# A change to a kernel

A Trainium2 kernel in raw Bass. Each change is traced through the code before it is run; then its result is given, and at the end why.

## The inputs

From the reference program:

~~~python
kernel_name = 'mk_recurrent_d1_jaxref_r2_ae2d22'
~~~

The reference program's inputs, by name, type and shape:

~~~text
L0_attn_x: float32 [4, 1024, 1024]
L0_attn_wq: float32 [1024, 1024]
L0_attn_wk: float32 [256, 1024]
L0_attn_wv: float32 [256, 1024]
L0_attn_wo: float32 [1024, 1024]
L0_ffn_in_gamma: float32 [1024]
L0_ffn_in_beta: float32 [1024]
L0_ffn_agg_w: float32 [1024, 1024]
L0_ffn_agg_b: float32 [1024]
L0_ffn_pn_gamma: float32 [1024]
L0_ffn_pn_beta: float32 [1024]
L0_ffn_d1_w: float32 [1024, 4096]
L0_ffn_d1_b: float32 [4096]
L0_ffn_d2_w: float32 [4096, 1024]
L0_ffn_d2_b: float32 [1024]
L0_ffn_bc_w: float32 [1024, 1024]
L0_ffn_bc_b: float32 [1024]
L0_ffn_gate_w: float32 [1024, 1024]
L0_ffn_gate_b: float32 [1024]
L0_ffn_out_gamma: float32 [1024]
L0_ffn_out_beta: float32 [1024]
~~~

## The kernel

This version passes the check below. Parts that the changes do not touch are left out, as marked.

~~~python
from contextlib import ExitStack
import numpy as np
import concourse.bass as bass
from concourse import mybir
F32 = mybir.dt.float32
F32R = mybir.dt.float32r
BF16 = mybir.dt.bfloat16
ALU = mybir.AluOpType
ACT = mybir.ActivationFunctionType
AX = mybir.AxisListType
P = 128
B, T, D = 4, 1024, 1024
H, KV, HD = 32, 8, 32
REP = H // KV
FF = 4096
STEPS = 4
KT = D // P
NT = T // P
HALF = T // 2
# ... lines 20 to 22 left out
CH = FF // D
# ... lines 24 to 26 left out
def f32(ap):
    return ap.bitcast(F32)
# ... lines 29 to 103 left out
def build_kernel(nc, x, wqT, wkT, wvT, woT, in_g, in_b, agg_w, agg_b, pn_g, pn_b, d1_w, d1_b, d2_w, d2_b,
# ... lines 105 to 107 left out
    xt_d = dram("xt_scratch", (B, 2, P, KT, T), F32)
# ... lines 109 to 112 left out
    with ExitStack() as outer:
# ... lines 114 to 120 left out
        project_phase(nc, x, wqT, wkT, wvT, rope_c, rope_s, xt_d, q_d, k_d, v_d,
                      ident, ident16, mask_q, mask_k, mhalf)
        bcast = osb("bcast", [P, B, D], F32)
        attention_phase(nc, x, in_g, in_b, agg_w, agg_b, pn_g, pn_b, d1_w, d1_b, d2_w, d2_b, bc_b, pick,
                        q_d, k_d, v_d, y_d, ident, ident16, mask_q, mask_k, mhalf, bcast)
        output_phase(nc, x, woT, gate_w, gate_b, out_g, out_b, xt_d, y_d, mhalf, bcast, out)
def project_phase(nc, x, wqT, wkT, wvT, rope_c, rope_s, xt_d, q_d, k_d, v_d,
# ... lines 128 to 130 left out
    QK = PAIRS * 256
    WN = QK + 256 + KV * HD
    with ExitStack() as ctx:
        def sb(name, shape, dt):
            return ctx.enter_context(nc.sbuf_tensor(name, shape, dt))
        def ps(name, shape, dt):
            return ctx.enter_context(nc.psum_tensor(name, shape, dt))
        def sem(name):
            return ctx.enter_context(nc.semaphore(name))
        w1 = sb("w1", [P, KT, WN], F32R)
        w2 = sb("w2", [P, KT, WN], F32R)
        xin = sb("xin", [P, 4, D], F32)
# ... lines 143 to 156 left out
        w_in, w1_done, w2_done = [sem(f"p_w_in{i}") for i in range(4)], sem("p_w1"), sem("p_w2")
# ... lines 158 to 169 left out
        wst = [(rtf[:, 0:QK], rtf[:, QK:WN]), (csf[:, 0:QK], csf[:, QK:WN]),
               (r1f, vof[:, 0:WN - QK]), (r2f, vof[:, WN - QK:2 * (WN - QK)])]
        NW = len(wst)
# ... lines 173 to 177 left out
        def _(sp):
            sp.dma_start(xin[:], x_block(0)).then_inc(x_in, 16)
            for k in range(KT):
                if k >= NW:
                    sp.wait_ge(w2_done, k - NW + 1)
                for src, place, c0, w in srcs:
                    sp.dma_start(wst[k % NW][place][:, c0:c0 + w], src[k * P:(k + 1) * P, :]).then_inc(w_in[k % NW], 16)
            sp.wait_ge(w2_done, KT)
# ... lines 186 to 189 left out
            def turn(b, final):
                for half in range(2):
                    n = 2 * b + half
                    sp.wait_ge(x2_done, KT * n + KT)
                    for p in range(2):
                        sp.dma_start(xt_d[bass.ds(b, 1), p, :, :, half * HALF:(half + 1) * HALF]
                                     .rearrange("a p k t -> (a p) k t"), f32(xt[p][half][:])).then_inc(xt_out[half], 16)
                    for q in range(NP):
                        sp.wait_ge(r2_done, NP * n + q + 2)
                        dst, blk = (q_d, b * PAIRS + q) if q < PAIRS else (k_d, b)
                        for part, r in enumerate((r1, r2)):
                            sp.dma_start(dst[bass.ds(blk, 1), part, :, :, half * HALF:(half + 1) * HALF]
# ... lines 202 to 208 left out
            with sp.Fori(0, B - 1) as b:
# ... lines 210 to 217 left out
        def _(pool):
# ... lines 219 to 235 left out
            def turn(b, final):
                for half in range(2):
# ... lines 238 to 240 left out
                    for q in range(NP):
                        pool.wait_ge(r1_done, NP * n + q + 1)
                        nc.gpsimd.tensor_tensor(r2[:], rt[:, 0:2, :], f32(r1[:]), ALU.subtract).then_inc(r2_done, 1)
            with pool.Fori(0, B - 1) as b:
# ... lines 245 to 247 left out
        def _(act):
            def round_x(m, par, k):
                act.wait_ge(tr_done, KT * m + k + 1)
                nc.scalar.activation(xt[0][par][:, k, :], tr[k % 2][:], ACT.Copy).then_inc(x1_done, 1)
            for k in range(KT):
                act.wait_ge(w_in[k % NW], 48 * (k // NW + 1))
                for place, (c0, c1) in enumerate(parts):
                    last = nc.scalar.activation(w1[:, k, c0:c1], wst[k % NW][place], ACT.Copy)
                last.then_inc(w1_done, 1)
                round_x(0, 0, k)
            def turn(b, final):
                for half in range(2):
                    n = 2 * b + half
                    for q in range(NP):
# ... lines 262 to 269 left out
                        nc.scalar.activation(r1[:], rt[:, 0:2, :], ACT.Copy).then_inc(r1_done, 1)
                    for t in range(4):
# ... lines 272 to 274 left out
                        nc.scalar.activation(vo[:, :, t, :], pv[t % 2][:, 0:KV * HD]
                                             .rearrange("p (g d) -> p g d", g=KV), ACT.Copy).then_inc(vo_done, 1)
                        for k in x_tiles(NP + t, final and half):
                            round_x(n + 1, 1 - half, k)
            with act.Fori(0, B - 1) as b:
# ... lines 280 to 282 left out
        def _(dve):
# ... lines 284 to 299 left out
            def normalise(m):
                dve.wait_ge(rstd_done, m + 1)
                for t in range(4):
                    nc.vector.tensor_scalar(xin[:, t, :], xin[:, t, :], mv[:, t, 0:1], rstd[:, t:t + 1],
                                            ALU.subtract, ALU.mult).then_inc(xn_done, 1)
            def rest_x(m, par, k):
                dve.wait_ge(x1_done, KT * m + k + 1)
                nc.vector.tensor_tensor(xt[1][par][:, k, :], tr[k % 2][:], f32(xt[0][par][:, k, :]),
                                        ALU.subtract).then_inc(x2_done, 1)
            statistics(0)
            normalise(0)
            for k in range(KT):
                dve.wait_ge(w1_done, k + 1)
                for place, (c0, c1) in enumerate(parts):
                    last = nc.vector.tensor_tensor(w2[:, k, c0:c1], wst[k % NW][place], f32(w1[:, k, c0:c1]), ALU.subtract)
                last.then_inc(w2_done, 1)
                rest_x(0, 0, k)
            dve.wait_ge(cs_in, 32)
            def turn(b, final):
                for half in range(2):
                    n = 2 * b + half
                    tok = slice(half * HALF, (half + 1) * HALF)
                    for q in range(NP):
# ... lines 323 to 326 left out
                        bank = eo[(half + q) % 2]
                        dve.wait_ge(pair_done, NP * n + q + 1)
                        dve.wait_ge(r2_done, NP * n + q + 1)
                        for o, e, s in ((0, 0, 0), (1, 0, 1), (2, 1, 1), (3, 1, 0)):
                            last = nc.vector.tensor_tensor(rt[:, o, :], bank[:, e, :], cs[:, s, tok], ALU.mult)
                        last.then_inc(mul_done, 1)
                        dve.wait_ge(mul_done, NP * n + q + 3)
                        nc.vector.tensor_tensor(rt[:, 0, :], rt[:, 0, :], rt[:, 2, :], ALU.subtract)
# ... lines 335 to 340 left out
            with dve.Fori(0, B - 1) as b:
# ... lines 342 to 344 left out
        def _(pe):
            def transpose_x(m, k, first=False):
                if k == 0:
                    pe.wait_ge(xn_done, 4 * m + 4)
                if not (first and k < 2):
# ... lines 350 to 353 left out
            def product(out, lhs, rhs):
                parts = [(0, 0), (0, 1), (1, 0)]
                for k in range(KT):
                    for a, c in parts:
                        last = nc.tensor.matmul(out, lhs[a](k), rhs[c](k), start=(k == 0 and (a, c) == (0, 0)),
                                                stop=(k == KT - 1 and (a, c) == (1, 0)))
                return last
            ws = (w1, w2)
            pe.wait_ge(const_ready, 8)
            for k in range(KT):
                transpose_x(0, k, first=True)
            pe.wait_ge(w2_done, KT)
            def turn(b, final):
                for half in range(2):
                    n = 2 * b + half
                    xs = [lambda k, p=p: xt[p][half][:, k, :] for p in range(2)]
                    pe.wait_ge(x2_done, KT * n + KT)
                    for q in range(NP):
                        bank = eo[(half + q) % 2]
                        pe.wait_ge(mul_done, NP * n + q + 1)
                        for e in range(2):
                            c0 = q * 256 + e * P
                            last = product(bank[:, e, :], [lambda k, w=w: w[:, k, c0:c0 + P] for w in ws], xs)
# ... lines 377 to 380 left out
                    for t in range(4):
                        pe.wait_ge(vo_done, 4 * n + t + 1)
                        last = product(pv[t % 2][:, 0:KV * HD],
                                       [lambda k, p=p: xt[p][half][:, k, t * P:(t + 1) * P] for p in range(2)],
                                       [lambda k, w=w: w[:, k, QK + 256:WN] for w in ws])
# ... lines 386 to 388 left out
            with pe.Fori(0, B - 1) as b:
# ... lines 390 to 394 left out
def attention_phase(nc, x, in_g, in_b, agg_w, agg_b, pn_g, pn_b, d1_w, d1_b, d2_w, d2_b, bc_b, pick,
                    q_d, k_d, v_d, y_d, ident, ident16, mask_q, mask_k, mhalf, bcast):
    QR = 3 * HD
    with ExitStack() as ctx:
        def sb(name, shape, dt):
            return ctx.enter_context(nc.sbuf_tensor(name, shape, dt))
        def ps(name, shape, dt):
            return ctx.enter_context(nc.psum_tensor(name, shape, dt))
        def sem(name):
            return ctx.enter_context(nc.semaphore(name))
# ... lines 405 to 417 left out
        wch = [sb(f"wch{i}", [P, 4, D], F32) for i in range(2)]
# ... lines 419 to 439 left out
        xl, gl, bl = (pr[0][0:B, r, 0:D] for r in range(3))
# ... lines 441 to 472 left out
        def turns(engine, turn):
            with engine.Fori(0, STEPS) as s:
                with engine.Fori(0, CH - 1) as c:
# ... lines 476 to 483 left out
        def _(sp):
# ... lines 485 to 492 left out
            def d1_chunk(c):
                return lambda r: d1_w[r:r + 256, bass.ds(c * D, D)]
            def d2_chunk(c):
                return lambda r: d2_w[bass.ds(c * D + r, 256), :]
            def load_q(half, par, blk):
                done = (q0_in, q1_in)[half][par]
                for p0, part in ((0, 0), (HD, 0), (2 * HD, 1)):
                    sp.dma_start(f32(qs[par][p0:p0 + HD, :, half * HALF:(half + 1) * HALF]),
                                 q_d[bass.ds(blk, 1), part].rearrange("a e (f g) t -> (a e f) g t", g=2 * REP)
                                 [:, par * REP:(par + 1) * REP, half * HALF:(half + 1) * HALF]).then_inc(done, 16)
            def load_k(par, m):
                for p0, np_, part in ((0, 2 * HD, slice(0, 2)), (2 * HD, HD, slice(0, 1))):
                    sp.dma_start(f32(ks[par][p0:p0 + np_]), k_d[bass.ds(m // KV, 1), part]
# ... lines 506 to 532 left out
            load_w(0, whole(d1_w[:, 0:D]))
            sp.wait_ge(tr_full, 4)
            load_w(1, whole(d1_w[:, 0:D]))
# ... lines 536 to 583 left out
        def _(pool):
# ... lines 585 to 587 left out
            nc.gpsimd.memset(onesd[:], 1.0 / D).then_inc(init, 1)
# ... lines 589 to 646 left out
        def _(act):
            def copy_burst(tu):
                act.wait_ge(tr_full, tu + 1)
                nc.scalar.activation(fsb[:], trp[:], ACT.Copy).then_inc(tr_free, 1)
            def max_rows(half, tu):
                act.wait_ge(tr_full, tu + 1)
                nc.scalar.activation(mt[half][:], trp[0:REP, :], ACT.Copy).then_inc(tr_free, 1)
            def copy_y(half, k, pieces):
                act.wait_ge(pv_done, pieces)
                act.wait_ge(y_out[half], 16 * k + 1)
                nc.scalar.activation(ys[half][:], yp[:], ACT.Copy).then_inc(ys_done, 1)
# ... lines 658 to 695 left out
            for b in range(B):
                act.wait_ge(pick_done, b + 1)
                nc.scalar.activation(bcast[:, b, :], mxp[b % 2][:], ACT.Copy).then_inc(bcast_done, 1)
        @block.vector
        def _(dve):
# ... lines 701 to 709 left out
            def layernorm_sum():
                nc.vector.tensor_reduce(s1[:], th[:].rearrange("p k r -> p r k"), AX.X, ALU.add).then_inc(ln_sum, 1)
            def layernorm_centre(tu, base):
                dve.wait_ge(tr_full, tu + 1)
                nc.vector.tensor_tensor(cen[:], th[:], rows(trp[:, 0:B]), ALU.subtract).then_inc(tr_free, 1)
                dve.wait_ge(tr_free, tu + 2)
                link(nc.vector.tensor_tensor(sq[:], cen[:], cen[:], ALU.mult), base)
                nc.vector.tensor_reduce(s2[:], sq[:].rearrange("p k r -> p r k"), AX.X, ALU.add).then_inc(ln_sum, 1)
# ... lines 718 to 734 left out
            def row_max(k, count, par):
                i, h, per = MX[k]
                dve.wait_ge(mx_done, count + 1)
# ... lines 738 to 747 left out
            def chunk_out(tu, base):
                dve.wait_ge(tr_full, tu + 1)
                v = trp[:].rearrange("p (c n k r) -> p n c r k", c=4, n=2, k=2)
                for nb in range(2):
                    last = nc.vector.tensor_reduce(fr[:, 4 * nb:4 * nb + 4, :], v[:, nb, :, 0:B, :], AX.X, ALU.add)
# ... lines 753 to 758 left out
            for k, eps in enumerate((EPS_X, EPS_F)):
# ... lines 760 to 765 left out
                link(nc.vector.tensor_scalar(xl, xl, lmv[:, 0:1], lrs[:], ALU.subtract, ALU.mult), 0)
# ... lines 767 to 793 left out
            def turn(s, c, par, use):
# ... lines 795 to 825 left out
                if par == 1:
                    assert links["n"] == LINKS_TURN + ("l0" in use) * LINKS_STEP, links["n"]
# ... lines 828 to 834 left out
        def _(pe):
            def scores_max(k, count, par, first=False):
                i, h0, per = MX[k]
                if not first:
                    pe.wait_ge(mx_free, count - 1)
                bank, step = mxp[k % 2], 2 * HALF // per
                for hh in range(per):
                    lhs = qs[par][0:QR, h0 + hh, i * P:(i + 1) * P]
                    w = [256, 256, 384, 512][i % 4]
                    if per == 1:
                        nc.tensor.matmul(bank[:, 0:512], lhs, ks[par][0:QR, 0:512], start=True, stop=True)
                        last = nc.tensor.matmul(bank[:, 512:512 + w], lhs, ks[par][0:QR, 512:512 + w], start=True, stop=True)
                    else:
                        last = nc.tensor.matmul(bank[:, hh * step:hh * step + w], lhs, ks[par][0:QR, 0:w], start=True, stop=True)
                last.then_inc(mx_done, 1)
            def scores(u, count, par):
                _, j, i = ST[u]
                pe.wait_ge(act_done, count - 1 + A0)
                bank = stp[u % 2][:].rearrange("p (h t) -> p h t", h=REP)
                last = nc.tensor.matmul(bank, ks[par][:, j * P:(j + 1) * P], qs[par][:, :, i * P:(i + 1) * P],
                                        start=True, stop=i != j)
                if i == j:
                    last = nc.tensor.matmul(bank, ident16[:], mask_k[:].unsqueeze(1).to_broadcast([P, REP, P]),
# ... lines 858 to 898 left out
            def mean(tu, v, count):
                fill(tu)
                pe.wait_ge(ln_sum, count)
# ... lines 902 to 910 left out
            for k in range(MX_LATE):
# ... lines 912 to 926 left out
                scores_max(k, k, 0, first=k < 2)
# ... lines 928 to 932 left out
            def turn(s, c, par, use):
# ... lines 934 to 936 left out
                for u in range(NST):
                    if u == 0:
                        pe.wait_ge(m_in[par], (it + 1) * 16)
                    if u == HALF_ST:
                        pe.wait_ge(m_in[2 + par], (it + 1) * 16)
                    scores(u, n * NST + u, par)
                    for e in PLAN[u]:
                        if e[0] == "pv":
                            _, half, j = e
                            if e[1:] in CARRIED:
                                pe.wait_ge(act_done, n * NST + A0)
                                values(half, j, 1 - par)
                                continue
                            pe.wait_ge(act_done, n * NST + LAST_UNIT[(half, j)] + 1 + A0)
                            if j == 0:
                                pe.wait_ge(ys_done, 2 * n + half + 2)
                            if (half, j) == (0, 0):
                                pe.wait_ge(v_in[par], (it + 1) * 16)
                            values(half, j, par)
                        elif e[0] == "ss":
                            if e[1] == 1:
                                pe.wait_ge(add_done, NADD * n + 4)
                            else:
                                pe.wait_ge(add0_done, 3 * n + 3)
                            prob_sums(e[1], tb + use[("ss", e[1])])
                        elif e[0] == "mx":
                            ahead = e[1] < MX_LATE
                            if e[1] == 0:
                                pe.wait_ge(k_in[1 - par], (it + 1 + par) * 32)
                                pe.wait_ge(q0_in[1 - par], (it + 1 + par) * 48)
                            if e[1] == MX_HALF:
                                pe.wait_ge(q1_in[1 - par], (it + 1 + par) * 48)
                            scores_max(e[1], (n + ahead) * NMX + e[1], 1 - par if ahead else par)
                        elif e[0] == "mt":
                            if e[1] == 1:
                                pe.wait_ge(mx_free, (n + 1) * NMX)
                                max_transpose(1, tb + use[e], par)
                            else:
                                pe.wait_ge(mx_free, (n + 1) * NMX + MX_HALF)
                                max_transpose(0, tb + use[e], 1 - par)
                        elif e[0] in ("fa", "fb"):
                            if e == ("fa", 0) and par == 0:
                                pe.wait_ge(t_done, s + 2)
                            elif e == ("fa", 0):
                                pe.wait_ge(h_done, it + 1)
                            burst(0 if e[0] == "fa" else 1, tb + use[e[0]], h_in if par else t_in,
                                  (n + 2) * 32, parts=e[1:])
                        elif e[0] == "ft":
                            burst_transpose(tb + use["ft"])
                        elif e[0] in ("l0", "l1") and e[0] in use:
                            k = int(e[0] == "l1")
                            mean(tb + use[e[0]], s2 if k else s1, (s + 1) * 2 + k + 1)
            turns(pe, turn)
            pe.wait_ge(act_done, GROUPS * NST + A0)
            values(1, 6, 1)
            values(1, 7, 1)
            pe.wait_ge(t_done, STEPS + 3)
            burst(0, LAST, h_in, (GROUPS + 2) * 32)
            burst(1, LAST + 1, h_in, (GROUPS + 2) * 32)
            pe.wait_ge(add_done, NADD * GROUPS + 4)
            prob_sums(1, LAST + 2)
            pe.wait_ge(mx_free, GROUPS * NMX + MX_LATE)
            pe.wait_ge(c_in, 16 * 13)
            pe.wait_ge(t_done, STEPS + 4)
            for b in range(B):
                if b >= 2:
                    pe.wait_ge(bcast_done, b - 1)
                for nb in range(2):
                    last = nc.tensor.matmul(mxp[b % 2][:, nb * HALF:(nb + 1) * HALF], picks[:, (2 * b + nb) * P:(2 * b + nb + 1) * P],
                                            fsb[:], start=True, stop=True)
                last.then_inc(pick_done, 1)
LINKS_TURN = 1
LINKS_STEP = 4
def output_phase(nc, x, woT, gate_w, gate_b, out_g, out_b, xt_d, y_d, mhalf, bcast, out):
    TILES = B * NT
    with ExitStack() as ctx:
        def sb(name, shape, dt):
            return ctx.enter_context(nc.sbuf_tensor(name, shape, dt))
        def ps(name, shape, dt):
            return ctx.enter_context(nc.psum_tensor(name, shape, dt))
        def sem(name):
            return ctx.enter_context(nc.semaphore(name))
        g1, g2 = (sb(f"g{i}", [P, KT, D], F32R) for i in (1, 2))
# ... lines 1020 to 1031 stand in the diff
        ve = sb("o_ve", [P, 1], F32)
        rstd = sb("o_rstd", [P, 2], F32)
        gp = [ps(f"gp{i}", [P, D], F32) for i in range(2)]
# ... lines 1035 to 1040 stand in the diff
        link_s, ve_done, rstd_done = sem("o_link"), sem("o_ve_done"), sem("o_rstd_done")
        gb_done, gate_done, z_done, sig_done, a_done, o_free = (
            sem(f"o_{i}") for i in ("gb", "gate", "z", "sig", "a", "o_free"))
        block = ctx.enter_context(nc.Block())
        pieces = [(gate_w, g1, g2, k) for k in range(KT)] + [(woT, o1, o2, k) for k in range(KT)]
        @block.sync
        def _(sp):
            def load_x(n):
# ... lines 1049 to 1068 stand in the diff
        @block.gpsimd
        def _(pool):
            def load_xa(nn):
                pool.sem_inc(issue, 1)
                for part in range(2):
                    nc.gpsimd.dma_start(xa[part][:], xt_d[bass.ds(nn // NT, 1), part, :, :, bass.ds((nn % NT) * P, P)]
                                        .rearrange("a p k t -> (a p) k t")).then_inc(xa_in, 16)
            def load_ya(nn):
                pool.sem_inc(issue, 1)
                nc.gpsimd.dma_start(yr[:], y_d[bass.ds(1 + (nn // NT) * KV, KV), :, bass.ds((nn % NT) * P, P)]
                                    .rearrange("g p t -> p g t")).then_inc(ya_in, 16)
            def power(n, k):
# ... lines 1081 to 1114 stand in the diff
                dve.sem_inc(w, v)
# ... lines 1116 to 1130 stand in the diff
                        ins.then_inc(link_s, 1)
                        dve.wait_ge(link_s, n * LINKS + count["n"])
                    def stats(src, eps, which):
                        for cc in range(2):
                            last = nc.vector.bn_stats(bst[:, cc, :], src[:, cc * 512:(cc + 1) * 512])
                        link(last)
                        dve.sem_inc(issue_v, 1)
                        link(nc.vector.bn_aggr(mv[:], bst[:].rearrange("p a b -> p (a b)")))
                        nc.vector.tensor_scalar(ve[:], mv[:, 1:2], eps, None, ALU.add).then_inc(ve_done, 1)
                        dve.wait_ge(rstd_done, 2 * n + which + 1)
                    dve.wait_ge(g_done, n + 1)
                    dve.wait_ge(out_done[par], m * 16 + 1)
                    nc.vector.tensor_tensor(A[:], gp[par][:], vecs[:, 0, :], ALU.add).then_inc(gb_done, 1)
                    dve.wait_ge(xs_in, 16 * (n + 1))
                    stats(X, EPS_X, 0)
                    dve.wait_ge(gate_done, n + 1)
                    link(nc.vector.tensor_scalar(A[:], X[:], mv[:, 0:1], rstd[:, 0:1], ALU.subtract, ALU.mult))
                    link(nc.vector.tensor_tensor(C[:], C[:], bcast[:, bass.ds(n // NT, 1), :]
                                                 .rearrange("p a d -> p (a d)"), ALU.mult))
                    link(nc.vector.tensor_tensor(A[:], A[:], C[:], ALU.add))
                    stats(A, EPS_F, 1)
                    link(nc.vector.tensor_scalar(A[:], A[:], mv[:, 0:1], rstd[:, 1:2], ALU.subtract, ALU.mult))
                    link(nc.vector.tensor_tensor(A[:], A[:], vecs[:, 1, :], ALU.mult))
                    nc.vector.tensor_tensor(A[:], A[:], vecs[:, 2, :], ALU.add).then_inc(z_done, 1)
                    dve.wait_ge(o_done, n + 1)
                    dve.wait_ge(z_done, n + 1)
                    dve.wait_ge(sig_done, n + 1)
                    link(nc.vector.tensor_tensor(A[:], A[:], C[:], ALU.mult))
# ... lines 1159 to 1193 stand in the diff
def columns(v):
    return np.ascontiguousarray(np.asarray(v).reshape(-1, P).T)
def rope_tables():
    theta = np.float32(1.0) / np.power(np.float32(10000.0), np.arange(0, HD, 2, dtype=np.float32) / np.float32(HD))
    freqs = np.arange(T, dtype=np.float32)[None, :] * theta.astype(np.float32)[:, None]
    return [np.ascontiguousarray(np.repeat(f(freqs).astype(np.float32), 8, axis=0)) for f in (np.cos, np.sin)]
def row_picks():
    pick = np.zeros((P, 2 * B, P), np.float32)
    for b in range(B):
        for nb in range(2):
            for kh in range(2):
                pick[32 * (2 * nb + kh) + b, 2 * b + nb] = 1.0
    return pick
def kernel(**inputs):
    import concourse.bacc as _bacc
    from concourse.bass_utils import run_bass_kernel_spmd as _run
    a = {k: np.asarray(v) for k, v in inputs.items()}
    f = {k.removeprefix("L0_ffn_").removeprefix("L0_attn_"): v for k, v in a.items()}
    rope_c, rope_s = rope_tables()
    row = lambda v: np.ascontiguousarray(v.reshape(1, -1))
    arrays = {
        "x": np.ascontiguousarray(f["x"].reshape(B * T, D)),
        "wqT": pair_rows(f["wq"], H), "wkT": pair_rows(f["wk"], KV),
        "wvT": np.ascontiguousarray(f["wv"].T), "woT": np.ascontiguousarray(f["wo"].T),
        "in_g": row(f["in_gamma"]), "in_b": row(f["in_beta"]),
        "agg_w": f["agg_w"], "agg_b": columns(f["agg_b"]),
        "pn_g": columns(f["pn_gamma"]), "pn_b": columns(f["pn_beta"]),
        "d1_w": np.concatenate([f["d1_w"], f["bc_w"]], axis=1),
        "d1_b": np.ascontiguousarray(f["d1_b"].reshape(CH, KT, P).transpose(0, 2, 1)),
        "d2_w": f["d2_w"], "d2_b": columns(f["d2_b"]), "bc_b": row(f["bc_b"]),
        "gate_w": f["gate_w"], "gate_b": row(f["gate_b"]), "out_g": row(f["out_gamma"]), "out_b": row(f["out_beta"]),
        "rope_c": rope_c, "rope_s": rope_s, "pick": row_picks().reshape(P, 2 * B * P),
    }
    nc = _bacc.Bacc("TRN2", target_bir_lowering=False, num_devices=1)
    named, aps = {}, {}
    for name, v in arrays.items():
        named[f"in_{name}"] = np.ascontiguousarray(v)
        aps[name] = nc.dram_tensor(f"in_{name}", v.shape, mybir.dt.from_np(v.dtype), kind="ExternalInput").ap()
    aps["out"] = nc.dram_tensor("out", (B * T, D), F32, kind="ExternalOutput").ap()
    build_kernel(nc, **aps)
    r = _run(nc, [named], core_ids=[0])
    return r.results[0]["out"].reshape(B, T, D)
~~~

## The check

Each version is built for the chip and then run in the instruction-level simulator with its race detector on. The run must end, and the outputs must be finite and agree with the reference within bounds. A version can fail by a data race, a semaphore race, a deadlock, NaN or inf, wrong values, a read of memory that it has not written, or a refusal by the build. The simulator fills memory that was never written with NaN and refuses most reads of bytes that still belong to an earlier tile.

## Change 1, to the kernel above

~~~diff
--- before.py
+++ after.py
@@ -1020,12 +1020,14 @@
         o1, o2 = (sb(f"o{i}", [P, KT, D], F32R) for i in (1, 2))
         xa = [sb(f"xa{i}", [P, KT, P], F32R) for i in range(2)]
         ya = [sb(f"ya{i}", [P, KT, P], F32R) for i in range(2)]
+        xb = [sb(f"xb{i}", [P, KT, P], F32R) for i in range(2)]
         yr = sb("yr", [P, KT, P], F32)
         xs = [sb(f"xs{i}", [P, D], F32) for i in range(2)]
         a = [sb(f"a{i}", [P, D], F32) for i in range(2)]
-        c = [sb(f"c{i}", [P, D], F32) for i in range(2)]
-        wst = a + c
+        c = sb("c", [P, D], F32)
+        wst = a + [c, xs[1]]
         NW = len(wst)
+        YA_AT = KT + 1
         vecs = sb("vecs", [P, 3, D], F32)
         bst = sb("o_bst", [P, 2, 6], F32)
         mv = sb("o_mv", [P, 2], F32)
@@ -1035,6 +1037,7 @@
         op = [ps(f"op{i}", [P, D], F32) for i in range(2)]
         w_in = [sem(f"o_w_in{i}") for i in range(NW)]
         w1_done, w2_done, vec_in = sem("o_w1"), sem("o_w2"), sem("o_vec_in")
+        xb_in = sem("o_xb_in")
         xa_in, ya_in, xs_in, out_done = sem("o_xa_in"), sem("o_ya_in"), sem("o_xs_in"), [sem(f"o_out{i}") for i in range(2)]
         g_done, o_done, issue, issue_v = sem("o_g"), sem("o_o"), sem("o_issue"), sem("o_issue_v")
         y1_done, y2_done = sem("o_y1"), sem("o_y2")
@@ -1049,20 +1052,25 @@
                 return x[bass.ds(n * P, P), :]
             for n, (src, _, w2, k) in enumerate(pieces):
                 sp.dma_start(wst[n % NW][:], src[k * P:(k + 1) * P, :]).then_inc(w_in[n % NW], 16)
-                if n == KT + 1:
+                if n == 2 * KT - 1:
                     for r, v in enumerate((gate_b, out_g, out_b)):
                         sp.dma_start(vecs[:, r, :], v.partition_broadcast(P)).then_inc(vec_in, 16)
                     sp.dma_start(xs[0][:], x[0:P, :]).then_inc(xs_in, 16)
                 if n >= NW - 1:
                     sp.wait_ge(w2_done, n - NW + 2)
-            with sp.Fori(0, TILES // 2) as m:
+            def pair(m, begun):
                 for par in range(2):
                     n = m * 2 + par
                     nn = (n + 1) % TILES
+                    if begun and par == 0:
+                        sp.wait_ge(w2_done, 2 * KT)
                     sp.wait_ge(out_done[1 - par], m * 16 + 1 if par == 0 else m * 16 + 17)
                     sp.dma_start(xs[1 - par][:], load_x(nn)).then_inc(xs_in, 16)
                     sp.wait_ge(a_done, n + 1)
                     sp.dma_start(out[bass.ds(n * P, P), :], a[par][:]).then_inc(out_done[par], 16)
+            pair(0, True)
+            with sp.Fori(1, TILES // 2) as m:
+                pair(m, False)
             for par in range(2):
                 sp.wait_ge(out_done[par], 16 * (TILES // 2) + 1)
             sp.wait_ge(xs_in, 16 * (TILES + 1))
@@ -1081,34 +1089,55 @@
                 pool.wait_ge(ve_done, n * 2 + k + 1)
                 nc.gpsimd.tensor_tensor(rstd[:, k:k + 1], ve[:], mhalf[:, 0:1], ALU.pow).then_inc(rstd_done, 1)
             load_xa(0)
+            for part in range(2):
+                nc.gpsimd.dma_start(xb[part][:], xt_d[0, part, :, :, P:2 * P]).then_inc(xb_in, 16)
             pool.wait_ge(w1_done, KT // 2)
             load_ya(0)
-            with pool.Fori(0, TILES) as n:
+            pool.wait_ge(y2_done, 1)
+            load_ya(1)
+            pool.wait_ge(g_done, 2)
+            load_xa(2)
+            power(0, 0)
+            power(0, 1)
+            pool.wait_ge(o_done, 2)
+            load_ya(2)
+            power(1, 0)
+            power(1, 1)
+            with pool.Fori(2, TILES) as n:
                 pool.wait_ge(y2_done, n + 1)
                 load_ya((n + 1) % TILES)
                 pool.wait_ge(g_done, n + 1)
                 load_xa((n + 1) % TILES)
                 power(n, 0)
                 power(n, 1)
-            pool.wait_ge(xa_in, 32 * (TILES + 1))
+            pool.wait_ge(xa_in, 32 * TILES)
             pool.wait_ge(ya_in, 16 * (TILES + 1))
         @block.scalar
         def _(act):
             for n, (_, w1, w2, k) in enumerate(pieces):
                 act.wait_ge(w_in[n % NW], 16 * (n // NW + 1))
                 nc.scalar.activation(w1[:, k, :], wst[n % NW][:], ACT.Copy).then_inc(w1_done, 1)
-            act.wait_ge(ya_in, 16)
-            nc.scalar.activation(ya[0][:], yr[:], ACT.Copy).then_inc(y1_done, 1)
-            with act.Fori(0, TILES // 2) as m:
+                if n == YA_AT:
+                    act.wait_ge(ya_in, 16)
+                    nc.scalar.activation(ya[0][:], yr[:], ACT.Copy).then_inc(y1_done, 1)
+            act.wait_ge(ya_in, 32)
+            act.wait_ge(g_done, 2)
+            nc.scalar.activation(xb[0][:], yr[:], ACT.Copy).then_inc(y1_done, 1)
+            def pair(m, begun):
                 for par in range(2):
                     n = m * 2 + par
                     act.wait_ge(gb_done, n + 1)
-                    nc.scalar.activation(c[par][:], a[par][:], ACT.Sigmoid).then_inc(gate_done, 1)
+                    nc.scalar.activation(c[:], a[par][:], ACT.Sigmoid).then_inc(gate_done, 1)
                     act.wait_ge(z_done, n + 1)
-                    nc.scalar.activation(c[par][:], a[par][:], ACT.Sigmoid).then_inc(sig_done, 1)
+                    nc.scalar.activation(c[:], a[par][:], ACT.Sigmoid).then_inc(sig_done, 1)
+                    if begun and par == 0:
+                        continue
                     act.wait_ge(o_done, n + 1)
                     act.wait_ge(ya_in, 16 * (n + 2))
                     nc.scalar.activation(ya[0][:], yr[:], ACT.Copy).then_inc(y1_done, 1)
+            pair(0, True)
+            with act.Fori(1, TILES // 2) as m:
+                pair(m, False)
         @block.vector
         def _(dve):
             for w, v in ((out_done[0], 1), (out_done[1], 1), (o_free, 2)):
@@ -1116,15 +1145,18 @@
             for n, (_, w1, w2, k) in enumerate(pieces):
                 dve.wait_ge(w1_done, n + 1)
                 nc.vector.tensor_tensor(w2[:, k, :], wst[n % NW][:], f32(w1[:, k, :]), ALU.subtract).then_inc(w2_done, 1)
+                if n == YA_AT:
+                    dve.wait_ge(y1_done, 1)
+                    nc.vector.tensor_tensor(ya[1][:], yr[:], f32(ya[0][:]), ALU.subtract).then_inc(y2_done, 1)
             dve.wait_ge(w2_done, 2 * KT)
+            dve.wait_ge(y1_done, 2)
+            nc.vector.tensor_tensor(xb[1][:], yr[:], f32(xb[0][:]), ALU.subtract).then_inc(y2_done, 1)
             dve.wait_ge(vec_in, 48)
-            dve.wait_ge(y1_done, 1)
-            nc.vector.tensor_tensor(ya[1][:], yr[:], f32(ya[0][:]), ALU.subtract).then_inc(y2_done, 1)
             LINKS = 10
-            with dve.Fori(0, TILES // 2) as m:
+            def pair(m, begun):
                 for par in range(2):
                     n = m * 2 + par
-                    A, C, X = a[par], c[par], xs[par]
+                    A, C, X = a[par], c, xs[par]
                     count = {"n": 0}
                     def link(ins):
                         count["n"] += 1
@@ -1159,35 +1191,54 @@
                     nc.vector.tensor_tensor(A[:], op[par][:], A[:], ALU.mult).then_inc(o_free, 1)
                     dve.wait_ge(o_free, n + 3)
                     nc.vector.tensor_tensor(A[:], A[:], X[:], ALU.add).then_inc(a_done, 1)
+                    assert count["n"] == LINKS, count
+                    if begun and par == 0:
+                        continue
                     dve.wait_ge(y1_done, n + 2)
                     nc.vector.tensor_tensor(ya[1][:], yr[:], f32(ya[0][:]), ALU.subtract).then_inc(y2_done, 1)
-                    assert count["n"] == LINKS, count
+            pair(0, True)
+            with dve.Fori(1, TILES // 2) as m:
+                pair(m, False)
         @block.tensor
         def _(pe):
-            def product(bank, lhs, ws, first):
+            def k_step(bank, lhs, ws, k):
+                for pa, pw in ((0, 0), (1, 0), (0, 1)):
+                    for half in range(2):
+                        cols = slice(half * HALF, (half + 1) * HALF)
+                        last = nc.tensor.matmul(bank[:, cols], lhs[pa][:, k, :], ws[pw][:, k, cols],
+                                                start=(k == 0 and (pa, pw) == (0, 0)),
+                                                stop=(k == KT - 1 and (pa, pw) == (0, 1)))
+                return last
+            def gate(n, par):
+                pe.wait_ge(xa_in, 32 * n)
+                pe.wait_ge(gb_done, n - 1)
                 for k in range(KT):
-                    for pa, pw in ((0, 0), (1, 0), (0, 1)):
-                        if first is not None and pa == 0 and pw == 0:
-                            pe.wait_ge(w2_done, first + k + 1)
-                        for half in range(2):
-                            cols = slice(half * HALF, (half + 1) * HALF)
-                            last = nc.tensor.matmul(bank[:, cols], lhs[pa][:, k, :], ws[pw][:, k, cols],
-                                                    start=(k == 0 and (pa, pw) == (0, 0)),
-                                                    stop=(k == KT - 1 and (pa, pw) == (0, 1)))
-                return last
-            def tile(n, par, first):
-                pe.wait_ge(xa_in, 32 * (n + 1))
-                if not first:
-                    pe.wait_ge(gb_done, n - 1)
-                product(gp[par], xa, (g1, g2), 0 if first else None).then_inc(g_done, 1)
+                    last = k_step(gp[par], xa, (g1, g2), k)
+                last.then_inc(g_done, 1)
+            def out_product(n, par, lhs, first=False):
                 pe.wait_ge(y2_done, n + 1)
                 pe.wait_ge(o_free, n + 1)
-                product(op[par], ya, (o1, o2), KT if first else None).then_inc(o_done, 1)
-            tile(0, 0, True)
-            tile(1, 1, True)
+                for k in range(KT):
+                    if first:
+                        pe.wait_ge(w2_done, KT + k + 1)
+                    last = k_step(op[par], lhs, (o1, o2), k)
+                last.then_inc(o_done, 1)
+            pe.wait_ge(xa_in, 32)
+            for k in range(KT):
+                pe.wait_ge(w2_done, k + 1)
+                last = k_step(gp[0], xa, (g1, g2), k)
+                if k == 0:
+                    pe.wait_ge(xb_in, 32)
+                if k == KT - 1:
+                    last.then_inc(g_done, 1)
+                last = k_step(gp[1], xb, (g1, g2), k)
+            last.then_inc(g_done, 1)
+            out_product(0, 0, ya, True)
+            out_product(1, 1, xb)
             with pe.Fori(1, TILES // 2) as m:
                 for par in range(2):
-                    tile(m * 2 + par, par, False)
+                    gate(m * 2 + par, par)
+                    out_product(m * 2 + par, par, ya)
 def pair_rows(w, heads):
     w = np.asarray(w).reshape(heads // 8, 8, EO, 2, D)
     return np.ascontiguousarray(w.transpose(4, 0, 3, 2, 1).reshape(D, heads * HD))
~~~

### Trace

1. Hunks, in order.
 - Buffers: `xb` pair added (F32R, [P, KT, P]). `c` becomes one tile. `wst = a + [c, xs[1]]`, NW stays 4. `YA_AT = 9`. New semaphore `xb_in`.
 - sync: `vecs` and `xs[0]` loads move from piece 9 to piece 15. Pair 0 is peeled, with a wait on `w2_done`.
 - gpsimd: `xb` loads, `load_ya(1)`, peeled tiles 0 and 1, loop from 2, final `xa_in` count 32*TILES.
 - scalar: y split for tile 0 at piece 9, y of tile 1 into `xb[0]`, one `c`, pair 0 peeled.
 - vector: matching low parts into `ya[1]` and `xb[1]`, pair 0 peeled, assert moved.
 - tensor: gate products of tiles 0 and 1 interleaved by k, `out_product(1, 1, xb)`, loop from m = 1.

2. Space. Per partition: g1, g2, o1, o2 are 4 x 32768 = 131072. xa, ya, xb are 3 x 8192 = 24576. yr is 4096, xs 8192, a 8192, c 4096, vecs 12288. Sum 192512. `bst` 48, `mv` 8, `ve` 4, `rstd` 8: 192580. The outer `bcast` is 16384: 208964. The Trainium skill's SBUF page gives about 208 KiB usable, leaving about 3,900 bytes for the outer constants `ident`, `ident16`, the masks and `mhalf`. Their allocations are left out. A 128-column fp32 identity is 512 bytes, so the fit is close but probable. PSUM is unchanged: gp and op take 4 x 2 banks = 8.

3. Staging through `xs[1]`. Piece 3, 7, 11 and 15 land there. Before piece n+1 is issued, `sp.wait_ge(w2_done, n - NW + 2)` gives w2_done n-2, so piece n-3 has been consumed by DVE, and by ACT through `w1_done`. After piece 15 the wait is only 13. Can the tile-1 load of `xs[1]` overwrite piece 15? `if begun and par == 0: sp.wait_ge(w2_done, 2 * KT)` waits for 16 first. Closed.
 `xs[0]` is not staging. `a` and `c` are first reused after `dve.wait_ge(w2_done, 2 * KT)` on DVE, and ACT writes `c` only after `gb_done` 1, which follows that wait.

4. `xs_in` at the start. `xs[0]` is now issued after piece 15 and `xs[1]` soon after, possibly with both in flight. DVE tile 0 waits 16. Could `xs[1]` fill that count? Before, piece 10 to 12 loads were issued after `xs[0]`, and their completion was awaited (w2_done 13) before the second load. Now nothing issued after `xs[0]` is awaited. In the unchanged loop, load n+1 follows `out_done` of tile n-1, whose DMA was issued behind load n; nothing there awaits load n itself, so that order too rests on same-queue completion. The Trainium skill's DMA page warns that two DMAs sharing a semaphore may mix increments on hardware. Yet the loop's steady state relies on one queue's increments arriving in issue order, and under that same order the first 16 belong to `xs[0]`. This remains a small residue rather than a finding.

5. Loads on gpsimd. `load_xa(0)` gives xa_in 32. `xb_in` gets 2 x 16, awaited at 32 in full. `xt_d[0, part, :, :, P:2 * P]` is [P, KT, P], the same bytes as `load_xa(1)` would fetch, issued from gpsimd, which the DMA page allows to cast into F32R.
 `load_xa(2)` overwrites `xa` after `g_done` 2, past the last tile-0 read. xa_in becomes 64; `gate(2)` waits 32*2 = 64. Loop n = 2 loads tile 3: 96, and `gate(3)` waits 96. Total loads 1 + 1 + 30 = 32, so the final 32*TILES is met exactly.

6. The y chain. `load_ya(0)`: ya_in 16. ACT at piece 9 copies to `ya[0]`, y1_done 1. DVE at piece 9 waits for it, writes `ya[1]`, y2_done 1. Pool then does `load_ya(1)`: both readers of `yr` have finished, ya_in 32.
 ACT waits 32 and `g_done` 2, writes `xb[0]`, y1_done 2. DVE waits 2, writes `xb[1]`, y2_done 2. Is `xb` still being read for the gate of tile 1? The second `g_done` increment is on the last matmul from `xb`; the TensorE page says matmuls complete in program order, so 2 covers every earlier read. DVE inherits that through `y1_done`.
 Pool next waits `o_done` 2, which PE reaches only after y2_done 2, so `yr` is free for `load_ya(2)`: 48.

7. Joining the loop. ACT skips the y copy at n = 0. At n = 1 it waits o_done 2 and ya_in 16*3 = 48, writes `ya[0]`, y1_done 3. `ya` was last read by out product 0, covered. DVE at n = 1 waits `n + 2` = 3, gives y2_done 3. Pool n = 2 waits 3, loads tile 3: 64. PE out product 2 waits y2_done 3. ACT n = 2 waits 64.
 Middle, n = 15: pool waits y2_done 16, from DVE tile 14, and loads 16; ACT waits ya_in 272, and loads 0 to 16 are 17 x 16 = 272. Last, n = 31: ya_in 528 = 33 x 16, with loads 3 + 30 = 33. Final wait 16*(TILES+1) agrees.

8. Possible cycles. DVE stops at y1_done 2, which needs `g_done` 2. PE reaches that from w2_done 8, xa_in 32 and xb_in 32; none depends on DVE past its weight loop. ACT and DVE stops at piece 9 need only pool's `load_ya(0)`, which needs w1_done 4.
 Pool serves power(0,0) and power(0,1) before `o_done` 2. DVE tile 0 needs o_done 1: PE gets it from y2_done 1, initial o_free 2 and weights. o_done 2 needs y2_done 2 and o_free 2, both available before tile 1's statistics. power(1,·) follows, so DVE tile 1 proceeds. Then pool's loop waits y2_done 3 from the end of tile 1. SP's vecs load needs only w2_done 12. No cycle.

9. Single `c`. Tile n's last C read is `link(... A, C, ALU.mult)`, and link waits for its completion. Only afterwards does DVE issue `gb_done` n+2, which lets ACT write `c` for the next tile. Within a tile, ACT's second sigmoid waits `z_done`, after linked C reads. DVE reads after `gate_done` or `sig_done`. The reuse is serialised.

10. Tensor groups. Alternating k-steps write gp[0] and gp[1], in different banks, each half with its own start at k 0. No start clears another group's bank. `gate(n)` waits gb_done n-1: at n = 2, 1, so gp[0] was drained. `out_product(2)` waits o_free 3 = 2 initial plus tile 0. All three operand products remain, with the same start and stop. Weights are awaited before each k-step: k+1 for g, KT+k+1 for o.

11. Peeled indices with m = 0 are integers: `bass.ds(0, P)`, `bass.ds(n // NT, 1)`, waits such as `m * 16 + 1` = 1, supplied by the initial `sem_inc`. The link count is 2 + 1 + 2 + 2 + 2 + 1 = 10, so the moved assert holds and the next tile's base n*10 is right.

12. Weighing. No certain fault was met. The riskiest new access is the write of `xb` over the gate operand of tile 1, closed by `act.wait_ge(g_done, 2)` and carried to DVE by `y1_done` 2. Residual risks are the outer constants in about 4 KiB of space, and the shared `xs_in` count at the start. The forecast is a pass.

Verdict before the run: it passes the check (chance of passing: 84 in 100).

### Result

The version failed with a semaphore race.

~~~text
SemaphoreRace: DVE (I-7920) waits for semaphore $184 o_xs_in >= 16, which can be met by SP (I-7645) (incremented it to 16) and also by SP (I-7649) (incremented it to 32): on hardware the wait may pass after either.
~~~

## Trying a fix

Step 4 names this fault, then dismisses it as residue: SP (I-7645) is the `xs[0]` load and SP (I-7649) the `xs[1]` load, either able to satisfy DVE's `o_xs_in >= 16`. SP must await the first load before issuing the second; `vecs` and staging keep their new places.

~~~diff
--- before.py
+++ after.py
@@ -1065,4 +1065,5 @@
                     if begun and par == 0:
                         sp.wait_ge(w2_done, 2 * KT)
+                        sp.wait_ge(xs_in, 16)
                     sp.wait_ge(out_done[1 - par], m * 16 + 1 if par == 0 else m * 16 + 17)
                     sp.dma_start(xs[1 - par][:], load_x(nn)).then_inc(xs_in, 16)
~~~

The new wait puts the `xs[1]` increment after the first 16, so the wait of DVE has one source. SP has already issued `xs[0]`, so no cycle arises, and no count or buffer changes. From tile 1 on, loads keep the loop's old order behind the awaited `out` stores. The final counts of `xa_in`, `ya_in` and `xs_in` still agree. A second fault hidden behind this message, in the peeled handoffs or `xb`, is the remaining risk; a pass is likely. Chance of passing: 90 in 100.

The patched version passed the check.

The run confirms that the semaphore race is gone and that the peeled handoffs and `xb` raise no second fault; the patched version was not run on a chip. The added `sp.wait_ge(xs_in, 16)` cures the fault. It gives up only the overlap of the first two `xs` loads, and SP stands at that wait until `xs[0]` has landed. In the loop an awaited `out` store already does this work, so no other place needs mending.

## Why change 1 failed

A count that a wait does not include is safe when its increment is ordered after the wait, or after the increments the wait counted; the load of `xs[1]` had neither. The Trainium skill's DMA page agrees: a later DMA's engine completions can fill a shared count, so a chip could run `stats` on a partly stale `xs[0]` (not run). Before the change, the awaited piece 12, issued behind `xs[0]`, protected it.

The trace in hindsight. Step 4 noted "Now nothing issued after `xs[0]` is awaited", and then dismissed it as "a small residue" because the steady loop supposedly "relies on one queue's increments arriving in issue order". That equivalence was false. In the loop, load n+1 waits for `out_done` of tile n-1, a store issued after load n. The same page says an engine's semaphore write lands only after every earlier write from that engine. By that page's rule for k, these 128-partition transfers use all 16 engines, so full completion of the later store covers load n.

The prologue had the same protection until `n == 2 * KT - 1` put `xs[0]` behind the last piece. Step 12 repeated the mistake by ranking it as residual risk. The space worry in that step did not stop the failing version or the patched version.

To carry over. When two DMA loads share a semaphore and a wait counts only the first, find what orders the second load after that wait or after the full completion of the first, and look again whenever either load or a transfer between them is moved. A wait on transfers issued before the first load proves nothing about it. Without such an order, separate semaphores or an added wait cure the fault.
